# A change to a kernel

A Trainium2 kernel in raw Bass. Each change is traced through the code before it is run; then its result is given, and at the end why.

## The inputs

From the reference program:

~~~python
kernel_name = 'mk_audio_tower_d1_tok_audfeat512_r4_345cf1'
~~~

The reference program's inputs, by name, type and shape:

~~~text
x: float32 [8, 750, 80]
L0_tok_W: float32 [128, 400]
L0_tok_b: float32 [128]
L0_tok_gamma: float32 [128]
L0_tok_beta: float32 [128]
L0_ffn_fc1_w: float32 [512, 128]
L0_ffn_fc1_b: float32 [512]
L0_ffn_fc2_w: float32 [64, 512]
L0_ffn_fc2_b: float32 [64]
~~~

## The kernel

This version passes the check below. Parts that the changes do not touch are left out, as marked.

~~~python
import concourse.bass as bass
from concourse import mybir
from contextlib import ExitStack
FP32 = mybir.dt.float32
F32R = mybir.dt.float32r
FP16 = mybir.dt.float16
ALU = mybir.AluOpType
ACT = mybir.ActivationFunctionType
B, L, D = 8, 750, 80
TAPS = 5
C = 128
HID = 512
T = L - (TAPS - 1)
NP = T // 2
P = 128
EPS = 1e-5
NB = -(-NP // P)
NT = 2 * NB
ROWS = [min(P, NP - P * j) for j in range(NB)]
NPE = NP + 1
TPAD = NP + P * NB
ZW = 2 * NPE + P
PF = 2 * D
PB = PF - P
SPAN = 3
NPX = L // 2
XROWS = [min(P, NPX - P * j) for j in range(NB)]
XW = P + SPAN * PB
WPAD = D + P + SPAN * PF
X_DMAS = 5
KC = HID // P
CH = C // 2
RSQRT_STEPS = 10
LN_STEPS = 5 + RSQRT_STEPS
WARM_START = 9
WARM_NORM, WARM_Z = 12, 18
SHIFT = -64.0
def tower_kernel(nc, x, tok_w, tok_b, tok_gamma, tok_beta, fc1_w, fc1_b, fc2_w, fc2_b, consts, out):
    ctx = ExitStack()
    with ctx:
        def sb(name, shape, dt=FP32):
            return ctx.enter_context(nc.sbuf_tensor(name, shape, dt))
        def ps(name, shape, dt=FP32):
            return ctx.enter_context(nc.psum_tensor(name, shape, dt))
        def sem(name):
            return ctx.enter_context(nc.semaphore(name))
        warm = sb("warm", [P, 512], FP16)
        cst = sb("cst", [P, 2 * P])
        interp2, dup = cst[:, 0:P], cst[:, P:2 * P]
        ident = sb("ident", [P, P])[:, :]
        ident16 = sb("ident16", [P, P], FP16)
        wpad = sb("wpad", [P, WPAD])
        wb = sb("wb", [P, 2, SPAN, PB])
        bias_c = sb("bias_c", [P, 1])
        gamma_c = sb("gamma_c", [P, 1])
        beta_c = sb("beta_c", [P, 1])
        fc1_rows = sb("fc1_rows", [P, KC, C])
        fc1_bias = sb("fc1_bias", [P, KC])
        fc2_rows = sb("fc2_rows", [CH, HID])
        fc2_bias = sb("fc2_bias", [P, 1])
# ... lines 61 to 65 left out
        fc1_lo = sb("fc1_lo", [P, HID], F32R)
        fc2_hl = sb("fc2_hl", [P, KC, 2, CH], F32R)
        xin = [sb(f"xin{u}", [P, NB, XW]) for u in range(2)]
        xa_hi = [sb(f"xa_hi{u}", [P, NPX + 1], F32R) for u in range(2)]
# ... lines 70 to 107 left out
        g_hi = [sb(f"g_hi{u}", [P, KC, NPE], F32R) for u in range(2)]
        g_lo = [sb(f"g_lo{u}", [P, KC, NPE], F32R) for u in range(2)]
# ... lines 110 to 126 left out
        zt0_ps = [[bank67[:, par, :].bitcast(FP16)[:, 0:NPE] for par in range(2)],
                  [bank03[:, 2 + par, :].bitcast(FP16)[:, 0:NPE] for par in range(2)]]
        ll_ps = bank67[:, 0, 0:NPE]
        f_ps = bank03
        u_ps = bank67
        d_ps = bank45
        warm_ps = bank45[:, 1, :]
# ... lines 134 to 166 left out
        off0_ok, z_odd_ok, z_hi_odd_ok = sem("off0_ok"), sem("z_odd_ok"), sem("z_hi_odd_ok")
        z_lo_even_ok, z_even_tr = sem("z_lo_even_ok"), sem("z_even_tr")
        st2_ok = sem("st2_ok")
        off_ok = sem("off_ok")
        ln_step = sem("ln_step")
        z_ok, z_hi_ok, z_lo_ok = sem("z_ok"), sem("z_hi_ok"), sem("z_lo_ok")
        z_tr = sem("z_tr")
        zt_hi_ok, zt_lo_ok = sem("zt_hi_ok"), sem("zt_lo_ok")
        s_mm = sem("s_mm")
        e_ok = sem("e_ok")
        o_mm = sem("o_mm")
        rden_ok, h2_ok, n_ok = sem("rden_ok"), sem("h2_ok"), sem("n_ok")
        q_ok, ll2_ok, ll_hi_ok, ll_lo_ok = sem("q_ok"), sem("ll2_ok"), sem("ll_hi_ok"), sem("ll_lo_ok")
        r_ok = sem("r_ok")
        ll_tr = sem("ll_tr")
        ll_t_ok = sem("ll_t_ok")
        f_mm = sem("f_mm")
        g_ok = sem("g_ok")
        g_hi_dve, g_hi_act = sem("g_hi_dve"), sem("g_hi_act")
        g_lo_dve, g_lo_pool = sem("g_lo_dve"), sem("g_lo_pool")
        u_mm, u_ok, d_mm, o_ok = sem("u_mm"), sem("u_ok"), sem("d_mm"), sem("o_ok")
        block = ctx.enter_context(nc.Block())
        x_v = x.rearrange("b (p two) d -> b p (two d)", two=2)
        out_v = out.rearrange("b (p two) c -> b p (two c)", two=2)
        FULL = P * (NB - 1)
        def tile_cols(i):
            return (i // NB) * NP + (i % NB) * P
        @block.sync
        def _(sp):
            def load_x(b, u):
                sp.dma_start(xin[u][:, 0:NB - 1, 0:PF], x_v[b, 0:FULL, :].rearrange("(j p) n -> p j n", p=P))\
                  .then_inc(x_in[u], 16)
                sp.dma_start(xin[u][0:XROWS[-1], NB - 1, 0:PF], x_v[b, FULL:NPX, :]).then_inc(x_in[u], 16)
                for s in range(1, SPAN):
                    sp.dma_start(xin[u][:, 0:NB - 1, P + s * PB:P + (s + 1) * PB],
                                 x_v[b, s:s + FULL, P:PF].rearrange("(j p) n -> p j n", p=P)).then_inc(x_in[u], 16)
                at = x_v[b, FULL + 1:FULL + 2, P:PF].offset
                sp.dma_start(xin[u][0:ROWS[-1], NB - 1, PF:XW].rearrange("p (s n) -> p s n", n=PB),
                             bass.AP(tensor=x.tensor, offset=at, ap=[[PF, ROWS[-1]], [PF, SPAN - 1], [1, PB]]))\
                  .then_inc(x_in[u], 16)
            load_x(0, 0)
            load_x(1, 1)
            sp.dma_start(bias_c[:, :], tok_b.rearrange("(p a) -> p a", a=1)).then_inc(bias_in, 16)
            sp.wait_ge(x_tr, 1)
            load_x(2, 0)
            sp.dma_start(cst[:, :], consts[:, 0:2 * P]).then_inc(cst_in, 16)
            sp.dma_start(fc1_rows[:, :, :], fc1_w.rearrange("(k p) c -> p k c", p=P)).then_inc(fc_in, 16)
            sp.dma_start(fc2_rows[:, :], fc2_w).then_inc(fc_in, 16)
            sp.wait_ge(x_tr, 2)
            load_x(3, 1)
            for col, src in ((gamma_c, tok_gamma), (beta_c, tok_beta)):
                sp.dma_start(col[:, :], src.rearrange("(p a) -> p a", a=1)).then_inc(col_in, 16)
            for k in range(KC):
                sp.dma_start(fc1_bias[:, k:k + 1], fc1_b[P * k:P * k + P].rearrange("(p a) -> p a", a=1))\
                  .then_inc(col_in, 16)
            sp.dma_start(fc2_bias[0:CH, :], fc2_b.rearrange("(p a) -> p a", a=1)).then_inc(col_in, 16)
            with sp.Fori(2, B // 2) as i:
                for u in range(2):
                    sp.wait_ge(x_tr, 2 * i + u - 1)
                    load_x(2 * i + u, u)
            def store(b, u, turn):
                sp.wait_ge(o_ok, b + 1)
                sp.dma_start(out_v[b, 0:FULL, :].rearrange("(j p) n -> p j n", p=P),
                             o[u][:, 0:NB - 1, :, :].rearrange("p j t c -> p j (t c)"))\
                  .then_inc(out_done[u], 16)
                sp.dma_start(out_v[b, FULL:NP, :],
                             o[u][0:ROWS[-1], NB - 1, :, :].rearrange("p t c -> p (t c)"))\
                  .then_inc(out_done[u], 16)
            with sp.Fori(0, B // 2) as i:
                for u in range(2):
                    store(2 * i + u, u, i)
            for u in range(2):
                sp.wait_ge(out_done[u], 32 * (B // 2))
        @block.gpsimd
        def _(pool):
            pool.memset(shift_c[:, :], SHIFT).then_inc(cleared, 1)
            pool.memset(wpad[:, 0:D], 0.0)
            pool.memset(wpad[:, D + TAPS * D:], 0.0).then_inc(cleared, 1)
            for u in range(2):
                pool.memset(xa_hi[u][:, NPX:NPX + 1].bitcast(FP32), 0.0)
                pool.memset(xa_lo[u][:, NPX:NPX + 1].bitcast(FP32), 0.0)
                pool.memset(xb_hi[u][:, NP:NPE].bitcast(FP32), 0.0)
                pool.memset(xb_lo[u][:, NP:NPE].bitcast(FP32), 0.0)
            pool.memset(y[:, B * T:], 0.0)
            pool.memset(zt_hi[:, 2 * NPE:], 0.0)
            pool.memset(zt_lo[:, 2 * NPE:], 0.0)
            pool.memset(e[:, :, T:], 1.0)
            pool.memset(u_sb[0][:, NPE:], 0.0)
            pool.memset(u_sb[1][:, NPE:], 0.0).then_inc(r_ok, 1)
            for u in range(2):
                pool.memset(z[u][:, :, C:C + 1], 1.0).then_inc(cleared, 1)
            pool.wait_ge(folded_ok, 1)
            pool.tensor_tensor(fc2_hl[:, :, 1, :], fc2_raw.rearrange("p (k c) -> p k c", c=CH),
                               fc2_hl[:, :, 0, :].bitcast(FP32), ALU.subtract)
            pool.tensor_tensor(fc1_lo[:, :], fc1_raw, fc1_hi[:, :].bitcast(FP32), ALU.subtract)\
                .then_inc(fold_ok, 1)
            def residual(b):
                pool.wait_ge(n_ok, b + 1)
                pool.tensor_tensor(r[:, b, :, :].rearrange("p t c -> p (t c)"),
                                   h2[:, :, :].rearrange("p t c -> p (t c)"),
                                   n[:, :, :].rearrange("p t c -> p (t c)"), ALU.add).then_inc(r_ok, 1)
            with pool.Fori(0, B - 1) as b:
                residual(b)
            def split_g(b, u):
                if not (isinstance(b, int) and b < 2):
                    pool.wait_ge(u_mm, b - 1)
                for k in range(KC - 1):
                    pool.wait_ge(g_hi_act, (KC - 1) * b + k + 1)
                    pool.tensor_tensor(g_lo[u][:, k, :], g[u][:, k, :],
                                       g_hi[u][:, k, :].bitcast(FP32), ALU.subtract).then_inc(g_lo_pool, 1)
            for b in range(B):
                split_g(b, b % 2)
                if b == 4:
                    residual(B - 1)
        @block.tensor
        def _(pe):
            def keep_warm(products):
                for _ in range(products):
                    nc.tensor.matmul(warm_ps, warm[:, 0:P], warm[:, :], start=True, stop=True)
            def transpose_w(par):
                off = D * (1 - par)
                for s in range(SPAN):
                    nc.tensor.transpose(wt_ps[:, par, s, :], wpad[:, off + PF * s:off + PF * s + P], ident)
                if par == 0:
                    pe.wait_ge(wb_ok, 1)
                nc.tensor.transpose(wt_ps[0:SPAN * PB, par, SPAN, :],
                                    wb[:, par, :, :].rearrange("p s n -> p (s n)"), ident).then_inc(wt_tr, 1)
            def transpose_x(b, u, turn):
                pe.wait_ge(x_in[u], 16 * X_DMAS * (turn + 1))
                if not (isinstance(b, int) and b == 0):
                    pe.wait_ge(x_lo_ok, b)
                for j in range(NB):
                    last = nc.tensor.transpose(xa_ps[:, P * j:P * j + XROWS[j]], xin[u][0:XROWS[j], j, 0:P],
                                               ident[0:XROWS[j], 0:XROWS[j]])
                if isinstance(b, int) and b == 0:
                    last.then_inc(xa0_tr, 1)
                for j in range(NB):
                    last = nc.tensor.transpose(xb_ps[:, P * j:P * j + ROWS[j]], xin[u][0:ROWS[j], j, P:XW],
                                               ident[0:ROWS[j], 0:ROWS[j]])
                last.then_inc(x_tr, 1)
            def context_products(b, u):
                for par in range(2):
                    if not (isinstance(b, int) and b == 0):
                        pe.wait_ge(y_ok, 2 * b - 1 + par)
                    k = 0
                    for w, (xa, xb), ready in ((w_hi, (xa_hi, xb_hi), x_hi_ok), (w_hi, (xa_lo, xb_lo), x_lo_ok),
                                               (w_lo, (xa_hi, xb_hi), None)):
                        first = isinstance(b, int) and b == 0 and par == 0 and k == 0
                        if par == 0 and ready is not None and not first:
                            pe.wait_ge(ready, b + 1)
                        if ready is None and isinstance(b, int) and b == 0:
                            pe.wait_ge(w_lo_ok, par + 1)
                        for s in range(SPAN + 1):
                            if s < SPAN:
                                lhs, rhs = w[:, par, s, :], xa[u][:, s:s + NPE]
                            else:
                                if first:
                                    pe.wait_ge(x_hi_ok, 1)
                                lhs, rhs = w[0:SPAN * PB, par, s, :], xb[u][:, :]
                            last = nc.tensor.matmul(y_ps[:, par, 0:NPE], lhs, rhs,
                                                    start=(k == 0), stop=(k == 3 * (SPAN + 1) - 1))
                            k += 1
                        if first:
                            transpose_w(1)
                    last.then_inc(y_mm, 1)
                    if par == 0 and isinstance(b, int) and b == 0:
                        transpose_x(1, 1, 0)
                        pe.wait_ge(w_hi_ok, 2)
# ... lines 335 to 360 left out
            pe.wait_ge(fct_ok, 1)
            nc.tensor.matmul(fold_ps, interp2, fc1_t[:, :], start=True, stop=True).then_inc(fold_mm, 1)
            def start_attention():
                pe.wait_ge(y_ok, 2 * B)
                keep_warm(WARM_NORM)
                pe.wait_ge(x_lo_ok, B)
                for par in range(2):
                    if par == 0:
                        pe.wait_ge(h_ch_ok, 1)
                    else:
                        pe.wait_ge(h_ch_odd_ok, 1)
                    for j in range(NB):
                        at = par * NP + P * j
                        last = nc.tensor.transpose(h0_ps[:, par, j, :], h_ch[:, at:at + P], ident)
                    last.then_inc(h_even_tr if par == 0 else h_tr, 1)
                keep_warm(WARM_Z)
                pe.wait_ge(ident16_ok, 1)
                pe.wait_ge(h_ok, 1)
                pe.wait_ge(folded_ok, 1)
                for part, zs in enumerate((z_hi, z_lo)):
                    for par in range(2):
                        if part == 0:
                            pe.wait_ge(z_hi_ok if par == 0 else z_hi_odd_ok, 1)
                        else:
                            pe.wait_ge(z_lo_even_ok if par == 0 else z_lo_ok, 1)
                        for j in range(NB):
                            rows = min(P, NPE - P * j)
                            last = nc.tensor.transpose(zt0_ps[part][par][:, P * j:P * j + rows],
                                                       zs[0:rows, NB * par + j, :],
                                                       ident16[0:rows, 0:rows])
                        last.then_inc(z_even_tr if par == 0 else z_tr, 1)
            def transpose_h(b):
                pe.wait_ge(h_ch_ok, b + 1)
                pe.wait_ge(zt_hi_ok, b)
                pe.wait_ge(zt_lo_ok, b)
                if not (isinstance(b, int) and b == 1):
                    pe.wait_ge(ll_t_ok, b - 1)
                for i in range(NT):
                    at = tile_cols(i)
                    last = nc.tensor.transpose(h_ps[:, i, :], h_ch[:, at:at + P], ident)
                last.then_inc(h_tr, 1)
            def transpose_z(b):
                pe.wait_ge(z_hi_ok, b + 1)
                for part, zs in enumerate((z_hi, z_lo)):
                    if part:
                        pe.wait_ge(z_lo_ok, b + 1)
                    for i in range(NT):
                        par, j = i // NB, i % NB
                        rows = min(P, NPE - P * j)
                        at = par * NPE + P * j
                        last = nc.tensor.transpose(zt_ps[:, part, at:at + rows], zs[0:rows, i, :],
                                                   ident16[0:rows, 0:rows])
                    last.then_inc(z_tr, 1)
            def transpose_ll(b, dst):
                pe.wait_ge(ll_lo_ok, b + 1)
                for j in range(NB):
                    rows = min(P, NPE - P * j)
                    last = nc.tensor.transpose(dst[:, P * j:P * j + rows],
                                               ll_hl[0:rows, j, :, :].rearrange("p a c -> p (a c)").bitcast(FP32),
                                               ident[0:rows, 0:rows])
                last.then_inc(ll_tr, 1)
            def scores(b, i):
                at = (i // NB) * NPE + (i % NB) * P
                if not (isinstance(b, int) and b == 0 and i < 2):
                    pe.wait_ge(e_ok, NT * b + i - 1)
                for par in range(2):
                    cols = slice(par * NPE, par * NPE + NP)
                    dst = s_ps[:, i % 2, par, 0:NP]
                    nc.tensor.matmul(dst, zt_hi[:, at:at + P], zt_hi[:, cols], start=True, stop=False)
                    nc.tensor.matmul(dst, zt_hi[:, at:at + P], zt_lo[:, cols], start=False, stop=False)
                    last = nc.tensor.matmul(dst, zt_lo[:, at:at + P], zt_hi[:, cols], start=False, stop=True)
                last.then_inc(s_mm, 1)
            def attend(b, zu, i):
                par, j = i // NB, i % NB
                if j == 0:
                    if isinstance(b, int) and b == 0:
                        pe.wait_ge(y_ok, 2 * B)
                    else:
                        pe.wait_ge(h2_ok, 2 * b - 1 + par)
                for k in range(NT):
                    if i == 0:
                        pe.wait_ge(e_ok, NT * b + k + 1)
                    rows = ROWS[k % NB]
                    last = nc.tensor.matmul(o_ps[:, par, j * (C + 1):(j + 1) * (C + 1)],
                                            e[0:rows, k, tile_cols(i):tile_cols(i) + P],
                                            z[zu][0:rows, k, :], start=(k == 0), stop=(k == NT - 1))
                if j == NB - 1:
                    last.then_inc(o_mm, 1)
            def hidden(b):
                pe.wait_ge(ll_t_ok, b + 2)
                for k in range(KC):
                    if isinstance(b, int) and b == 0:
                        pe.wait_ge(e_ok, B * NT)
                    else:
                        pe.wait_ge(g_ok, KC * b - (KC - 1) + k)
                    rhs = ll_t[:, b, :]
                    nc.tensor.matmul(f_ps[:, k, 0:NPE], fc1_hi[:, P * k:P * k + P], rhs, start=True, stop=False)
                    nc.tensor.matmul(f_ps[:, k, 0:NPE], fc1_lo[:, P * k:P * k + P], rhs, start=False, stop=True)\
                      .then_inc(f_mm, 1)
            def attention(b, u, first=False, last=False):
                pe.wait_ge(zt_hi_ok, b + 1)
                pe.wait_ge(zt_lo_ok, b + 1)
                scores(b, 0)
                scores(b, 1)
                if not last:
                    transpose_h(b + 1)
                for i in range(2, NT):
                    scores(b, i)
                attend(b, u, 0)
                attend(b, u, 1)
                if last:
                    pe.wait_ge(fold_ok, 1)
                    hidden(0)
                attend(b, u, 2)
                attend(b, u, 3)
                if last:
                    hidden(1)
                else:
                    pe.wait_ge(h_ok, b + 2)
                    transpose_z(b + 1)
                attend(b, u, 4)
                if not first:
                    if not last:
                        pe.wait_ge(zt_hi_ok, b + 2)
                    transpose_ll(b - 1, ll_ps)
                attend(b, u, 5)
            start_attention()
            attention(0, 0, first=True)
            with pe.Fori(0, B // 2 - 1) as i:
                attention(2 * i + 1, 1)
                attention(2 * i + 2, 0)
            attention(B - 1, 1, last=True)
            def project(b, u):
                if isinstance(b, int) and b < 2:
                    pe.wait_ge(ll_t_ok, B)
                else:
                    pe.wait_ge(u_ok, b - 1)
                for k in range(KC):
                    if k == KC - 1:
                        pe.wait_ge(g_hi_dve, b + 1)
                    else:
                        pe.wait_ge(g_hi_act, (KC - 1) * b + k + 1)
                    lhs = fc2_hl[:, k, :, :].rearrange("p a c -> p (a c)")
                    nc.tensor.matmul(u_ps[:, u, 0:NPE], lhs, g_hi[u][:, k, :], start=(k == 0), stop=False)
                    if k == KC - 1:
                        pe.wait_ge(g_lo_dve, b + 1)
                    else:
                        pe.wait_ge(g_lo_pool, (KC - 1) * b + k + 1)
                    last = nc.tensor.matmul(u_ps[:, u, 0:NPE], lhs, g_lo[u][:, k, :], start=False, stop=(k == KC - 1))
                last.then_inc(u_mm, 1)
            def spread(b, u):
                pe.wait_ge(u_ok, b + 1)
                if isinstance(b, int) and b == 0:
                    pe.wait_ge(h2_ok, 2 * B)
                elif b > 1:
                    pe.wait_ge(o_ok, b - 1)
                for j in range(NB):
                    last = nc.tensor.matmul(d_ps[:, u, C * j:C * j + C], u_sb[u][:, P * j:P * j + P], dup,
                                            start=True, stop=True)
                last.then_inc(d_mm, 1)
            hidden(2)
            project(0, 0)
            project(1, 1)
            hidden(3)
            spread(0, 0)
            project(2, 0)
            hidden(4)
            spread(1, 1)
            project(3, 1)
            spread(2, 0)
            hidden(5)
            project(4, 0)
            pe.wait_ge(o_ok, 2)
            transpose_ll(B - 1, ll_last_ps)
            hidden(6)
            pe.wait_ge(ll_t_ok, B + 1)
            spread(3, 1)
            project(5, 1)
            spread(4, 0)
            hidden(7)
            project(6, 0)
            spread(5, 1)
            project(7, 1)
            spread(6, 0)
            spread(7, 1)
        @block.scalar
        def _(act):
            act.dma_start(ident, consts[:, 2 * P:3 * P]).then_inc(ident_in, 16)
            act.dma_start(wpad[:, D:D + TAPS * D], tok_w).then_inc(w_in, 16)
            act.wait_ge(cleared, 1)
            nc.scalar.activation(bn_half[:, :], shift_c[:, :], ACT.Exp).then_inc(table_ok, 1)
            nc.scalar.activation(ln_off[:, 0:1], shift_c[:, :], ACT.Copy).then_inc(ll_t_ok, 1)
            def weights_hi(par):
                act.wait_ge(wt_tr, par + 1)
                nc.scalar.activation(w_hi[:, par, 0:SPAN, :], wt_ps[:, par, 0:SPAN, :], ACT.Copy)
                nc.scalar.activation(w_hi[0:SPAN * PB, par, SPAN, :], wt_ps[0:SPAN * PB, par, SPAN, :], ACT.Copy)\
                  .then_inc(w_hi_ok, 1)
            def frames_hi(b, u):
                if isinstance(b, int) and b == 0:
                    act.wait_ge(xa0_tr, 1)
                    nc.scalar.activation(xa_hi[u][:, 0:NPX], xa_ps, ACT.Copy).then_inc(xa0_hi_ok, 1)
                    act.wait_ge(x_tr, 1)
                else:
                    act.wait_ge(x_tr, b + 1)
                    if not (isinstance(b, int) and b == 1):
                        act.wait_ge(y_mm, 2 * b - 2)
                    nc.scalar.activation(xa_hi[u][:, 0:NPX], xa_ps, ACT.Copy)
                nc.scalar.activation(xb_hi[u][:, 0:NP], xb_ps, ACT.Copy).then_inc(x_hi_ok, 1)
            def relu(b):
                for par in range(2):
                    act.wait_ge(y_mm, 2 * b + par + 1)
                    nc.scalar.activation(y[:, bass.ds(b * T + par * NP, NP)], y_ps[:, par, 0:NP], ACT.Relu,
                                         bias=bias_c[:, :]).then_inc(y_ok, 1)
# ... lines 574 to 584 left out
            relu(B - 1)
            nc.scalar.activation(ident16[:, :], ident, ACT.Copy).then_inc(ident16_ok, 1)
            act.wait_ge(col_in, 16 * (3 + KC))
            act.wait_ge(fct_tr, 1)
            nc.scalar.activation(fc1_t[:, :], fc1t_ps, ACT.Copy).then_inc(fct_ok, 1)
            nc.scalar.activation(fc2_hl[:, :, 0, :], fc2t_ps.rearrange("p (k c) -> p k c", c=CH), ACT.Copy)
            nc.scalar.activation(fc2_raw, fc2t_ps, ACT.Copy)
            act.wait_ge(fold_mm, 1)
            nc.scalar.activation(fc1_hi[:, :], fold_ps, ACT.Copy)
            nc.scalar.activation(fc1_raw, fold_ps, ACT.Copy).then_inc(folded_ok, 1)
            def normalise_channels(b):
                act.wait_ge(h_tr, b)
                nc.scalar.activation(h_ch[:, :], y[:, bass.ds(b * T, TPAD)], ACT.Identity,
                                     bias=bn_shift[:, :], scale=bn_scale[:, :]).then_inc(h_ch_ok, 1)
            def copy_h(b, u):
                act.wait_ge(h_tr, b + 1)
                if not (isinstance(b, int) and b < 2):
                    act.wait_ge(h2_ok, 2 * b - 2)
                nc.scalar.activation(h[u][:, :, :], h_ps, ACT.Copy).then_inc(h_ok, 1)
            def exponentials(b, i):
                act.wait_ge(s_mm, NT * b + i + 1)
                if i == 0 and not (isinstance(b, int) and b == 0):
                    act.wait_ge(o_mm, 2 * b)
                nc.scalar.activation(e[:, i, 0:T].rearrange("p (a n) -> p a n", a=2), s_ps[:, i % 2, :, 0:NP],
                                     ACT.Exp, bias=shift_c[:, :]).then_inc(e_ok, 1)
            def copy_zt_hi(b):
                act.wait_ge(z_tr, 2 * b + 1)
                if not (isinstance(b, int) and b == 0):
                    act.wait_ge(s_mm, NT * b)
                nc.scalar.activation(zt_hi[:, 0:2 * NPE], zt_ps[:, 0, 0:2 * NPE], ACT.Copy).then_inc(zt_hi_ok, 1)
            def second_norm(b):
                act.wait_ge(off_ok, b + 1)
                act.wait_ge(r_ok, b + 1)
                for i in range(NT):
                    last = nc.scalar.activation(n[:, i, :], h2[:, i, :], ACT.Identity,
                                                bias=ln_off[:, i:i + 1], scale=ln_rstd[:, i:i + 1])
                last.then_inc(n_ok, 1)
            def copy_ll(b, src):
                act.wait_ge(ll_tr, b + 2)
                nc.scalar.activation(ll_t[:, b, :], src, ACT.Copy).then_inc(ll_t_ok, 1)
            def attention(b, u, first=False, last=False):
                exponentials(b, 0)
                exponentials(b, 1)
                if not last:
                    copy_h(b + 1, 1 - u)
                for i in range(2, NT):
                    exponentials(b, i)
                if not last and not (isinstance(b, int) and b == B - 2):
                    normalise_channels(b + 2)
                if not first:
                    second_norm(b - 1)
                if not last:
                    copy_zt_hi(b + 1)
                if last:
                    gelu(0, 0)
                    gelu(1, 1)
                if not first:
                    copy_ll(b - 1, ll_ps)
            def gelu(b, u):
                for k in range(KC):
                    act.wait_ge(f_mm, KC * b + k + 1)
                    if k == 0 and not (isinstance(b, int) and b < 2):
                        act.wait_ge(g_lo_dve, b - 1)
                        act.wait_ge(g_lo_pool, (KC - 1) * (b - 1))
                    nc.scalar.activation(g[u][:, k, :], f_ps[:, k, 0:NPE], ACT.Gelu,
                                         bias=fc1_bias[:, k:k + 1]).then_inc(g_ok, 1)
                    if k == 1 and not (isinstance(b, int) and b < 2):
                        act.wait_ge(u_mm, b - 1)
                    if k > 0:
                        act.wait_ge(g_ok, KC * b + k)
                        nc.scalar.activation(g_hi[u][:, k - 1, :], g[u][:, k - 1, :], ACT.Copy)\
                          .then_inc(g_hi_act, 1)
            def start_attention():
                act.wait_ge(bn_ok, 2)
                nc.scalar.activation(h_ch[:, 0:NB * P], y[:, 0:NB * P], ACT.Identity,
                                     bias=bn_shift[:, :], scale=bn_scale[:, :]).then_inc(h_ch_ok, 1)
                for par in range(2):
                    if par == 0:
                        act.wait_ge(st_even_ok, 1)
                    else:
                        act.wait_ge(st2_ok, 1)
                    last = nc.scalar.activation(h[0][:, NB * par:NB * par + NB, :], h0_ps[:, par, :, :], ACT.Copy)
                last.then_inc(h_ok, 1)
                normalise_channels(1)
                act.wait_ge(h_ok, 1)
                act.wait_ge(off0_ok, 1)
                for i in range(NB, NT):
                    last = nc.scalar.activation(z[0][:, i, 0:C], h[0][:, i, :], ACT.Identity,
                                                bias=ln_off[:, i:i + 1], scale=ln_rstd[:, NT + i:NT + i + 1])
                last.then_inc(z_odd_ok, 1)
                act.wait_ge(z_odd_ok, 1)
                nc.scalar.activation(z_hi[:, NB:NT, :], z[0][:, NB:NT, 0:C], ACT.Copy).then_inc(z_hi_odd_ok, 1)
                act.wait_ge(z_even_tr, 1)
                nc.scalar.activation(zt_hi[:, 0:NPE], zt0_ps[0][0], ACT.Copy)
                act.wait_ge(z_tr, 1)
                nc.scalar.activation(zt_hi[:, NPE:2 * NPE], zt0_ps[0][1], ACT.Copy).then_inc(zt_hi_ok, 1)
            start_attention()
            attention(0, 0, first=True)
            with act.Fori(0, B // 2 - 2) as i:
                attention(2 * i + 1, 1)
# ... lines 685 to 687 left out
            attention(B - 1, 1, last=True)
            gelu(2, 0)
            gelu(3, 1)
            gelu(4, 0)
            second_norm(B - 1)
            gelu(5, 1)
            copy_ll(B - 1, ll_last_ps)
            gelu(6, 0)
            gelu(7, 1)
        @block.vector
        def _(dve):
# ... lines 699 to 707 left out
            def frames_lo(b, u):
                if isinstance(b, int) and b == 0:
                    dve.wait_ge(xa0_hi_ok, 1)
                else:
                    dve.wait_ge(x_hi_ok, b + 1)
                nc.vector.tensor_tensor(xa_lo[u][:, 0:NPX], xa_ps, xa_hi[u][:, 0:NPX].bitcast(FP32), ALU.subtract)
                if isinstance(b, int) and b == 0:
                    dve.wait_ge(x_hi_ok, 1)
                nc.vector.tensor_tensor(xb_lo[u][:, 0:NP], xb_ps, xb_hi[u][:, 0:NP].bitcast(FP32), ALU.subtract)\
                  .then_inc(x_lo_ok, 1)
            def channel_stats(b):
                for par in range(2):
                    dve.wait_ge(y_ok, 2 * b + par + 1)
                    nc.vector.bn_stats(bn[:, bass.ds(2 * b + par, 1), :].rearrange("p a s -> p (a s)"),
                                       y[:, bass.ds(b * T + par * NP, NP)]).then_inc(y_st, 1)
            def weights_lo(par):
                dve.wait_ge(w_hi_ok, par + 1)
                nc.vector.tensor_tensor(w_lo[:, par, 0:SPAN, :], wt_ps[:, par, 0:SPAN, :],
                                        w_hi[:, par, 0:SPAN, :].bitcast(FP32), ALU.subtract)
                nc.vector.tensor_tensor(w_lo[0:SPAN * PB, par, SPAN, :], wt_ps[0:SPAN * PB, par, SPAN, :],
                                        w_hi[0:SPAN * PB, par, SPAN, :].bitcast(FP32), ALU.subtract)\
                  .then_inc(w_lo_ok, 1)
# ... lines 730 to 742 left out
            def link(instruction):
                nonlocal at
                at = at + 1
                instruction.then_inc(bn_step, 1)
                dve.wait_ge(bn_step, at)
            dve.wait_ge(y_st, 2 * B)
            dve.wait_ge(table_ok, 1)
            dve.wait_ge(col_in, 16 * (3 + KC))
            mean, var = bn_mv[:, 0:1], bn_mv[:, 1:2]
            yk = [bn_y[:, k:k + 1] for k in range(8)]
# ... lines 753 to 770 left out
                def link(instruction):
                    nonlocal at
                    at = at + 1
                    instruction.then_inc(done, 1)
                    dve.wait_ge(done, at)
# ... lines 776 to 787 left out
            def add_attention(b, u):
                for par in range(2):
                    dve.wait_ge(o_mm, 2 * b + par + 1)
                    ov = o_ps[:, par, 0:NB * (C + 1)].rearrange("p (j c) -> p j c", c=C + 1)
                    nc.vector.reciprocal(rden[:, NB * par:NB * par + NB], ov[:, :, C]).then_inc(rden_ok, 1)
                    dve.wait_ge(rden_ok, 2 * b + par + 1)
                    if par == 0:
                        dve.wait_ge(r_ok, b + 1)
                    for j in range(NB):
                        i = NB * par + j
                        last = nc.vector.scalar_tensor_tensor(h2[:, i, :], ov[:, j, 0:C], rden[:, i:i + 1],
                                                              h[u][:, i, :], ALU.mult, ALU.add)
                    last.then_inc(h2_ok, 1)
                dve.wait_ge(h2_ok, 2 * b + 2)
                for i in range(NT):
                    last = nc.vector.bn_stats(ln[:, i, :], h2[:, i, :])
                last.then_inc(st2_ok, 1)
            def first_stats(b, u):
                dve.wait_ge(h_ok, b + 1)
                for i in range(NT):
                    last = nc.vector.bn_stats(ln[:, NT + i, :], h[u][:, i, :])
                last.then_inc(st2_ok, 1)
            def layer_norms(lo, hi, turn, stats):
                at = LN_STEPS * turn
                dve.wait_ge(st2_ok, stats)
                nc.vector.tensor_tensor(ln_dif[:, lo:hi], ln[:, lo:hi, 1], ln[:, lo:hi, 4], ALU.subtract)\
                  .then_inc(ln_step, 1)
                nc.vector.tensor_tensor(ln_sum[:, lo:hi, :], ln[:, lo:hi, 1:3], ln[:, lo:hi, 4:6], ALU.add)\
                  .then_inc(ln_step, 1)
                dve.wait_ge(ln_step, at + 1)
                nc.vector.scalar_tensor_tensor(ln_sq[:, lo:hi], ln_dif[:, lo:hi], C / 4.0, ln_dif[:, lo:hi],
                                               ALU.mult, ALU.mult).then_inc(ln_step, 1)
                dve.wait_ge(ln_step, at + 3)
                nc.vector.scalar_tensor_tensor(ln_var[:, lo:hi], ln_sq[:, lo:hi], C * EPS, ln_sum[:, lo:hi, 1],
                                               ALU.add, ALU.add).then_inc(ln_step, 1)
                nc.vector.tensor_scalar(ln_mean[:, lo:hi], ln_sum[:, lo:hi, 0], 0.5, None, ALU.mult)\
                  .then_inc(ln_step, 1)
                dve.wait_ge(ln_step, at + 5)
                rsqrt(ln_rstd[:, lo:hi], ln_var[:, lo:hi], [ln_y[:, k, lo:hi] for k in range(7)],
                      float(C) ** 0.5, ln_step, at + 5)
            def second_offsets():
                nc.vector.scalar_tensor_tensor(ln_off[:, :], ln_mean[:, 0:NT], -1.0, ln_rstd[:, 0:NT],
                                               ALU.mult, ALU.mult).then_inc(off_ok, 1)
# ... lines 831 to 857 left out
            def copy_zt_lo(b):
                if not (isinstance(b, int) and b == 0):
                    dve.wait_ge(s_mm, NT * b)
                dve.wait_ge(z_tr, 2 * b + 2)
                nc.vector.tensor_copy(zt_lo[:, 0:2 * NPE], zt_ps[:, 1, 0:2 * NPE]).then_inc(zt_lo_ok, 1)
            def attention(b, u, first=False, last=False):
                if not first:
                    add_attention(b - 1, 1 - u)
                if not last:
                    first_stats(b + 1, 1 - u)
                layer_norms(NT if first else 0, NT if last else 2 * NT, b + 1, 2 * b + 2 if not last else 2 * B - 1)
                if not first:
                    second_offsets()
                if not last:
                    first_norm(b + 1, 1 - u)
                if not first:
                    band(b - 1)
                if not last:
                    copy_zt_lo(b + 1)
            def start_attention():
                nc.vector.tensor_scalar(h_ch[:, NB * P:], y[:, NB * P:TPAD], bn_scale[:, :], bn_shift[:, :],
                                        ALU.mult, ALU.add).then_inc(h_ch_odd_ok, 1)
                for par in range(2):
                    dve.wait_ge(h_even_tr if par == 0 else h_tr, 1)
                    for j in range(NB):
                        last = nc.vector.bn_stats(ln[:, NT + NB * par + j, :], h0_ps[:, par, j, :])
                    last.then_inc(st_even_ok if par == 0 else st2_ok, 1)
                layer_norms(NT, 2 * NT, 0, 1)
                nc.vector.scalar_tensor_tensor(ln_off[:, :], ln_mean[:, NT:], -1.0, ln_rstd[:, NT:],
                                               ALU.mult, ALU.mult).then_inc(off0_ok, 1)
                dve.wait_ge(h_ok, 1)
                for i in range(NB):
                    last = nc.vector.tensor_scalar(z[0][:, i, 0:C], h[0][:, i, :], ln_mean[:, NT + i:NT + i + 1],
                                                   ln_rstd[:, NT + i:NT + i + 1], ALU.subtract, ALU.mult)
                last.then_inc(z_ok, 1)
                dve.wait_ge(z_ok, 1)
                nc.vector.tensor_copy(z_hi[:, 0:NB, :], z[0][:, 0:NB, 0:C]).then_inc(z_hi_ok, 1)
                dve.wait_ge(z_hi_ok, 1)
                nc.vector.tensor_tensor(z_lo[:, 0:NB, :], z[0][:, 0:NB, 0:C], z_hi[:, 0:NB, :], ALU.subtract)\
                  .then_inc(z_lo_even_ok, 1)
                dve.wait_ge(z_hi_odd_ok, 1)
                nc.vector.tensor_tensor(z_lo[:, NB:NT, :], z[0][:, NB:NT, 0:C], z_hi[:, NB:NT, :], ALU.subtract)\
                  .then_inc(z_lo_ok, 1)
                dve.wait_ge(z_even_tr, 2)
                nc.vector.tensor_copy(zt_lo[:, 0:NPE], zt0_ps[1][0])
                dve.wait_ge(z_tr, 2)
                nc.vector.tensor_copy(zt_lo[:, NPE:2 * NPE], zt0_ps[1][1]).then_inc(zt_lo_ok, 1)
            dve.wait_ge(bn_ok, 2)
            start_attention()
            attention(0, 0, first=True)
            with dve.Fori(0, B // 2 - 1) as i:
                attention(2 * i + 1, 1)
                attention(2 * i + 2, 0)
            attention(B - 1, 1, last=True)
            def split_g(b, u):
                if not (isinstance(b, int) and b < 2):
                    dve.wait_ge(u_mm, b - 1)
                dve.wait_ge(g_ok, KC * b + KC)
                k = KC - 1
                nc.vector.tensor_copy(g_hi[u][:, k, :], g[u][:, k, :]).then_inc(g_hi_dve, 1)
                dve.wait_ge(g_hi_dve, b + 1)
                nc.vector.tensor_tensor(g_lo[u][:, k, :], g[u][:, k, :], g_hi[u][:, k, :].bitcast(FP32),
                                        ALU.subtract).then_inc(g_lo_dve, 1)
            def band_change(b, u):
                dve.wait_ge(u_mm, b + 1)
                if not (isinstance(b, int) and b < 2):
                    dve.wait_ge(d_mm, b - 1)
                dve.wait_ge(ll_t_ok, b + 2)
                nc.vector.scalar_tensor_tensor(u_sb[u][:, 0:NPE], u_ps[:, u, 0:NPE], fc2_bias[:, :],
                                               ll_t[:, b, :].bitcast(FP32), ALU.add, ALU.subtract)\
                  .then_inc(u_ok, 1)
            def finish(b, u):
                dve.wait_ge(d_mm, b + 1)
                dve.wait_ge(r_ok, b + 2)
                if b >= 2:
                    dve.wait_ge(out_done[u], 32 * (b // 2))
                dv = d_ps[:, u, 0:NB * C].rearrange("p (j c) -> p j c", c=C)
                rv = r[:, b, :, :]
                for par in range(2):
                    last = nc.vector.tensor_tensor(o[u][:, :, par, :], dv, rv[:, NB * par:NB * par + NB, :],
                                                   ALU.add)
                last.then_inc(o_ok, 1)
            split_g(0, 0)
            split_g(1, 1)
            add_attention(B - 1, 1)
            split_g(2, 0)
            band_change(0, 0)
            band_change(1, 1)
            layer_norms(0, NT, B + 1, 2 * B)
            second_offsets()
            split_g(3, 1)
            finish(0, 0)
            band_change(2, 0)
            finish(1, 1)
            split_g(4, 0)
            band_change(3, 1)
            finish(2, 0)
            band(B - 1)
            split_g(5, 1)
            band_change(4, 0)
            finish(3, 1)
            split_g(6, 0)
            band_change(5, 1)
            finish(4, 0)
            split_g(7, 1)
            band_change(6, 0)
            finish(5, 1)
            band_change(7, 1)
            finish(6, 0)
            finish(7, 1)
_INS = ['x', 'L0_tok_W', 'L0_tok_b', 'L0_tok_gamma', 'L0_tok_beta', 'L0_ffn_fc1_w', 'L0_ffn_fc1_b',
        'L0_ffn_fc2_w', 'L0_ffn_fc2_b']
def _shape_constants():
    import numpy as np
    pos = np.linspace(0.0, 1.0, C, dtype=np.float32) * np.float32(CH - 1)
    i0 = np.clip(np.floor(pos).astype(np.int32), 0, CH - 2)
    w = pos - i0.astype(np.float32)
    a = np.zeros((C, CH), np.float32)
    a[np.arange(C), i0] += np.float32(1.0) - w
    a[np.arange(C), i0 + 1] += w
    half = np.zeros((CH, C), np.float32)
    half[np.arange(C) // 2, np.arange(C)] = 0.5
    return np.concatenate([a, a, np.concatenate([half, half], 0), np.eye(P, dtype=np.float32)], 1)
def kernel(**inputs):
    import numpy as _np
    import concourse.bacc as _bacc
    from concourse import mybir as _mybir
    from concourse.bass_utils import run_bass_kernel_spmd as _run
    nc = _bacc.Bacc("TRN2", target_bir_lowering=False, num_devices=1)
    arrays, args = {}, []
    for name in _INS:
        arrays[f"in_{name}"] = _np.ascontiguousarray(inputs[name])
    arrays["in_consts"] = _shape_constants()
    for name, a in arrays.items():
        args.append(nc.dram_tensor(name, a.shape, _mybir.dt.from_np(a.dtype), kind="ExternalInput").ap())
    args.append(nc.dram_tensor("out", (B, T, C), _mybir.dt.float32, kind="ExternalOutput").ap())
    tower_kernel(nc, *args)
    r = _run(nc, [arrays], core_ids=[0])
    return r.results[0]["out"]
~~~

## The check

Each version is built for the chip and then run in the instruction-level simulator with its race detector on. The run must end, and the outputs must be finite and agree with the reference within bounds. A version can fail by a data race, a semaphore race, a deadlock, NaN or inf, wrong values, a read of memory that it has not written, or a refusal by the build. The simulator fills memory that was never written with NaN and refuses most reads of bytes that still belong to an earlier tile. The race detector takes semaphore waits and drains, with what follows from them, as order. Queue order serves between TensorE's matmuls and transposes, except in the row-tile case below; on another engine it does not order a compute instruction's write after an earlier compute instruction's read, whatever the distance. It also counts as data races, when nothing orders them, two engines on one PSUM bank and 32-partition quadrant, reads included; two matmuls from different row tiles of one tiling mode into one bank and quadrant; and two Pool instructions in which different Q7 cores both read or both write the same 16 partitions, the cores being counted from each operand's start partition. A wait on an engine's compute instruction covers its earlier compute instructions. Most reads of SBUF or PSUM bytes last written under another tensor's name are refused, padding included.

## Change 1, to the kernel above

~~~diff
--- before.py
+++ after.py
@@ -34,6 +34,7 @@
 LN_STEPS = 5 + RSQRT_STEPS
 WARM_START = 9
 WARM_NORM, WARM_Z = 12, 18
+WHOLE = 2
 SHIFT = -64.0
 def tower_kernel(nc, x, tok_w, tok_b, tok_gamma, tok_beta, fc1_w, fc1_b, fc2_w, fc2_b, consts, out):
     ctx = ExitStack()
@@ -182,8 +183,8 @@
         ll_t_ok = sem("ll_t_ok")
         f_mm = sem("f_mm")
         g_ok = sem("g_ok")
-        g_hi_dve, g_hi_act = sem("g_hi_dve"), sem("g_hi_act")
-        g_lo_dve, g_lo_pool = sem("g_lo_dve"), sem("g_lo_pool")
+        g_hi_last, g_hi_act = sem("g_hi_last"), sem("g_hi_act")
+        g_lo_last, g_lo_pool = sem("g_lo_last"), sem("g_lo_pool")
         u_mm, u_ok, d_mm, o_ok = sem("u_mm"), sem("u_ok"), sem("d_mm"), sem("o_ok")
         block = ctx.enter_context(nc.Block())
         x_v = x.rearrange("b (p two) d -> b p (two d)", two=2)
@@ -270,13 +271,16 @@
             def split_g(b, u):
                 if not (isinstance(b, int) and b < 2):
                     pool.wait_ge(u_mm, b - 1)
-                for k in range(KC - 1):
-                    pool.wait_ge(g_hi_act, (KC - 1) * b + k + 1)
-                    pool.tensor_tensor(g_lo[u][:, k, :], g[u][:, k, :],
-                                       g_hi[u][:, k, :].bitcast(FP32), ALU.subtract).then_inc(g_lo_pool, 1)
+                for k in range(KC if b == WHOLE else KC - 1):
+                    if k < KC - 1:
+                        pool.wait_ge(g_hi_act, (KC - 1) * b + k + 1)
+                    else:
+                        pool.wait_ge(g_hi_last, b + 1)
+                    pool.tensor_tensor(g_lo[u][:, k, :], g[u][:, k, :], g_hi[u][:, k, :].bitcast(FP32),
+                                       ALU.subtract).then_inc(g_lo_pool if k < KC - 1 else g_lo_last, 1)
             for b in range(B):
                 split_g(b, b % 2)
-                if b == 4:
+                if b == 5:
                     residual(B - 1)
         @block.tensor
         def _(pe):
@@ -457,6 +461,24 @@
                     nc.tensor.matmul(f_ps[:, k, 0:NPE], fc1_hi[:, P * k:P * k + P], rhs, start=True, stop=False)
                     nc.tensor.matmul(f_ps[:, k, 0:NPE], fc1_lo[:, P * k:P * k + P], rhs, start=False, stop=True)\
                       .then_inc(f_mm, 1)
+            def project(b, u):
+                if isinstance(b, int) and b < 2:
+                    pe.wait_ge(ll_t_ok, B)
+                else:
+                    pe.wait_ge(u_ok, b - 1)
+                for k in range(KC):
+                    if k == KC - 1:
+                        pe.wait_ge(g_hi_last, b + 1)
+                    else:
+                        pe.wait_ge(g_hi_act, (KC - 1) * b + k + 1)
+                    lhs = fc2_hl[:, k, :, :].rearrange("p a c -> p (a c)")
+                    nc.tensor.matmul(u_ps[:, u, 0:NPE], lhs, g_hi[u][:, k, :], start=(k == 0), stop=False)
+                    if k == KC - 1:
+                        pe.wait_ge(g_lo_last, b + 1)
+                    else:
+                        pe.wait_ge(g_lo_pool, (KC - 1) * b + k + 1)
+                    last = nc.tensor.matmul(u_ps[:, u, 0:NPE], lhs, g_lo[u][:, k, :], start=False, stop=(k == KC - 1))
+                last.then_inc(u_mm, 1)
             def attention(b, u, first=False, last=False):
                 pe.wait_ge(zt_hi_ok, b + 1)
                 pe.wait_ge(zt_lo_ok, b + 1)
@@ -472,6 +494,8 @@
                     pe.wait_ge(fold_ok, 1)
                     hidden(0)
                 attend(b, u, 2)
+                if last:
+                    transpose_ll(b - 1, ll_ps)
                 attend(b, u, 3)
                 if last:
                     hidden(1)
@@ -479,9 +503,10 @@
                     pe.wait_ge(h_ok, b + 2)
                     transpose_z(b + 1)
                 attend(b, u, 4)
-                if not first:
-                    if not last:
-                        pe.wait_ge(zt_hi_ok, b + 2)
+                if last:
+                    project(0, 0)
+                elif not first:
+                    pe.wait_ge(zt_hi_ok, b + 2)
                     transpose_ll(b - 1, ll_ps)
                 attend(b, u, 5)
             start_attention()
@@ -490,24 +515,6 @@
                 attention(2 * i + 1, 1)
                 attention(2 * i + 2, 0)
             attention(B - 1, 1, last=True)
-            def project(b, u):
-                if isinstance(b, int) and b < 2:
-                    pe.wait_ge(ll_t_ok, B)
-                else:
-                    pe.wait_ge(u_ok, b - 1)
-                for k in range(KC):
-                    if k == KC - 1:
-                        pe.wait_ge(g_hi_dve, b + 1)
-                    else:
-                        pe.wait_ge(g_hi_act, (KC - 1) * b + k + 1)
-                    lhs = fc2_hl[:, k, :, :].rearrange("p a c -> p (a c)")
-                    nc.tensor.matmul(u_ps[:, u, 0:NPE], lhs, g_hi[u][:, k, :], start=(k == 0), stop=False)
-                    if k == KC - 1:
-                        pe.wait_ge(g_lo_dve, b + 1)
-                    else:
-                        pe.wait_ge(g_lo_pool, (KC - 1) * b + k + 1)
-                    last = nc.tensor.matmul(u_ps[:, u, 0:NPE], lhs, g_lo[u][:, k, :], start=False, stop=(k == KC - 1))
-                last.then_inc(u_mm, 1)
             def spread(b, u):
                 pe.wait_ge(u_ok, b + 1)
                 if isinstance(b, int) and b == 0:
@@ -519,7 +526,6 @@
                                             start=True, stop=True)
                 last.then_inc(d_mm, 1)
             hidden(2)
-            project(0, 0)
             project(1, 1)
             hidden(3)
             spread(0, 0)
@@ -530,12 +536,12 @@
             spread(2, 0)
             hidden(5)
             project(4, 0)
+            hidden(6)
             pe.wait_ge(o_ok, 2)
             transpose_ll(B - 1, ll_last_ps)
-            hidden(6)
+            project(5, 1)
             pe.wait_ge(ll_t_ok, B + 1)
             spread(3, 1)
-            project(5, 1)
             spread(4, 0)
             hidden(7)
             project(6, 0)
@@ -637,14 +643,15 @@
                     copy_zt_hi(b + 1)
                 if last:
                     gelu(0, 0)
-                    gelu(1, 1)
                 if not first:
                     copy_ll(b - 1, ll_ps)
+                if last:
+                    gelu(1, 1)
             def gelu(b, u):
                 for k in range(KC):
                     act.wait_ge(f_mm, KC * b + k + 1)
                     if k == 0 and not (isinstance(b, int) and b < 2):
-                        act.wait_ge(g_lo_dve, b - 1)
+                        act.wait_ge(g_lo_last, b - 1)
                         act.wait_ge(g_lo_pool, (KC - 1) * (b - 1))
                     nc.scalar.activation(g[u][:, k, :], f_ps[:, k, 0:NPE], ACT.Gelu,
                                          bias=fc1_bias[:, k:k + 1]).then_inc(g_ok, 1)
@@ -654,6 +661,10 @@
                         act.wait_ge(g_ok, KC * b + k)
                         nc.scalar.activation(g_hi[u][:, k - 1, :], g[u][:, k - 1, :], ACT.Copy)\
                           .then_inc(g_hi_act, 1)
+                if b == WHOLE:
+                    act.wait_ge(g_ok, KC * b + KC)
+                    nc.scalar.activation(g_hi[u][:, KC - 1, :], g[u][:, KC - 1, :], ACT.Copy)\
+                      .then_inc(g_hi_last, 1)
             def start_attention():
                 act.wait_ge(bn_ok, 2)
                 nc.scalar.activation(h_ch[:, 0:NB * P], y[:, 0:NB * P], ACT.Identity,
@@ -914,10 +925,10 @@
                     dve.wait_ge(u_mm, b - 1)
                 dve.wait_ge(g_ok, KC * b + KC)
                 k = KC - 1
-                nc.vector.tensor_copy(g_hi[u][:, k, :], g[u][:, k, :]).then_inc(g_hi_dve, 1)
-                dve.wait_ge(g_hi_dve, b + 1)
+                nc.vector.tensor_copy(g_hi[u][:, k, :], g[u][:, k, :]).then_inc(g_hi_last, 1)
+                dve.wait_ge(g_hi_last, b + 1)
                 nc.vector.tensor_tensor(g_lo[u][:, k, :], g[u][:, k, :], g_hi[u][:, k, :].bitcast(FP32),
-                                        ALU.subtract).then_inc(g_lo_dve, 1)
+                                        ALU.subtract).then_inc(g_lo_last, 1)
             def band_change(b, u):
                 dve.wait_ge(u_mm, b + 1)
                 if not (isinstance(b, int) and b < 2):
@@ -939,12 +950,11 @@
                 last.then_inc(o_ok, 1)
             split_g(0, 0)
             split_g(1, 1)
+            band_change(0, 0)
             add_attention(B - 1, 1)
-            split_g(2, 0)
-            band_change(0, 0)
-            band_change(1, 1)
             layer_norms(0, NT, B + 1, 2 * B)
             second_offsets()
+            band_change(1, 1)
             split_g(3, 1)
             finish(0, 0)
             band_change(2, 0)
~~~

### Trace

1. The hunks in order.
- `WHOLE = 2` is added.
- `g_hi_dve` and `g_lo_dve` become `g_hi_last` and `g_lo_last`.
- Pool `split_g` runs k = 0..3 for b = 2, its k = 3 waiting `g_hi_last` and incrementing `g_lo_last`. `residual(B - 1)` moves from after b = 4 to after b = 5.
- PE: the definition of `project` moves up. In the last attention, `transpose_ll` (bank67 half 0) goes after `attend` 2 and `project(0, 0)` (bank67 half 0) after `attend` 4.
- PE tail: `project(0, 0)` is removed. `hidden(6)` precedes `transpose_ll(7)`, and `project(5, 1)` precedes the wait `ll_t_ok` 9.
- ACT: `copy_ll(6)` goes between `gelu(0)` and `gelu(1)`. `gelu(2)` gains a copy to `g_hi[0][:, 3, :]` that increments `g_hi_last`.
- DVE: semaphores renamed, `split_g(2, 0)` removed, `band_change(0, 0)` moved ahead of `add_attention(7)`, `band_change(1, 1)` moved after `second_offsets`.

2. Does the last attention still run through? PE issues `hidden(0)` before `attend` 2, so f_mm reaches 4 and ACT can run `gelu(0)`. `transpose_ll(6, ll_ps)` needs ll_lo_ok 7 from DVE's `band(6)`, which waits on nothing that comes later on PE in the printed lines (band itself is partly left out). `copy_ll(6)` raises ll_t_ok to 1 + 7 = 8. `project(0, 0)` waits `ll_t_ok, B` = 8, so its write of bank67 half 0 follows ACT's read of `ll_ps`. It needs g_hi_act 1..3 from `gelu(0)`, g_lo_pool 1..3 from Pool, and g_hi_last 1 and g_lo_last 1 from DVE `split_g(0)`. That last one waits g_ok 4. No cycle.

3. Does `band_change(0, 0)` ahead of `add_attention(7)` block? It waits u_mm 1, given by `project(0, 0)`, which precedes `attend` 5 and needs no h2 of batch 7. Its other wait is ll_t_ok 2. `add_attention(7)` then waits o_mm 15 and 16. `attend` 3 needs h2_ok 14, from `add_attention(6)`, already done. Closed.

4. Data order of the new ACT copy into `g_hi[0][:, 3, :]` at b = 2. Earlier readers are DVE's subtract of b = 0, covered by `act.wait_ge(g_lo_last, b - 1)` = 1, and PE's project(0), covered by u_mm 1 at k = 1. Its source is covered by `act.wait_ge(g_ok, KC * b + KC)` = 12. Pool's k = 3 subtract reads SBUF only, has the same operand forms as its k < 3 instructions, and waits g_hi_last 3. DVE's next write to these bytes, b = 4, waits u_mm 3. These accesses close, provided the counts of the `_last` semaphores mean what their waiters think.

5. Who increments `g_hi_last`? DVE for b = 0 and 1, ACT for b = 2, DVE for b = 3..7. Is DVE's b = 3 increment after ACT's? `split_g(3, 1)` waits `g_ok` 16, reached by the last Gelu of `gelu(3)`, which stands after ACT's b = 2 copy; a wait on a compute instruction covers the earlier compute instructions of that engine. That side is ordered.

6. Is ACT's b = 2 increment after DVE's b = 1 increment? What ACT waits for on the way to its copy:
- `act.wait_ge(g_lo_last, b - 1)` = 1: only DVE's b = 0 subtract.
- `g_lo_pool` 3: Pool's b = 0 parts.
- `u_mm` 1: `project(0, 0)`, which itself waits only g_hi_last 1 and g_lo_last 1.
- `f_mm` 9..12: `hidden(2)`, which waits ll_t_ok 4 and `g_ok, KC * b - (KC - 1) + k` = 5..8. Those are ACT's own Gelus.
- `g_ok` 10, 11 and 12: its own.

PE issues `hidden(2)` before `project(1, 1)`, so the PE wait for g_hi_last 2 comes after it. In the moved order, the PE instructions before `hidden(2)` are attends, whose waits reach `add_attention(6)`, which DVE issues before `split_g(0)`. Nothing in this list comes from `split_g(1, 1)` on DVE.

7. Could DVE's b = 1 copy be forced early some other way? `split_g(1, 1)` waits g_ok 8, then does `.then_inc(g_hi_last, 1)`. From g_ok 8 on, ACT may proceed with `gelu(2)` while DVE has not yet made that copy. So ACT's increment can bring the count from 1 to 2. Then `pe.wait_ge(g_hi_last, b + 1)` in `project(1, 1)`, and DVE's own `dve.wait_ge(g_hi_last, b + 1)` = 2, can each be met by ACT's b = 2 increment in place of DVE's b = 1. Under the old semaphore only DVE incremented, so a count of 2 named one instruction; that no longer holds.

8. Does `g_lo_last` suffer likewise? Pool's b = 2 increment follows its wait g_hi_last 3, which requires all of DVE 0, DVE 1 and ACT 2 on g_hi_last. DVE's b = 1 subtract comes after that copy, and its g_lo_last increment is later still. Pool waits for no such increment: u_mm 1 and g_hi_act 7..9 do not supply it. So Pool's b = 2 and DVE's b = 1 increments are unordered too, and `project(1, 1)` waiting g_lo_last 2 and `gelu(3)` waiting g_lo_last 2 may be met by either.

9. Would likely timing hide it? Pool's and ACT's increments need a whole `hidden(2)` and four Gelus, so in a plain run DVE probably goes first and values would come out right. The detector judges by order from waits, not by the simulated time, so the absent order is still seen.

10. The rest of the tail. `project(2, 0)` waits 3 on both semaphores, supplied by ACT and Pool. `gelu(4)` waits g_lo_last 3. Pool `split_g(5)` before `residual(7)` needs `gelu(5)`, hence `hidden(5)`, `spread(2)` and u_ok 3; `finish(7)` alone needs r_ok 9. `hidden(6)` needs g_ok 21..24 from `gelu(5)`, and `copy_ll(7)` then waits for `transpose_ll(7)`, which PE reaches after o_ok 2. No deadlock in the printed lines.

11. Weighing: data accesses and progress close, but sharing `g_hi_last` between DVE and ACT leaves DVE's second increment unordered against ACT's, and `g_lo_last` repeats the fault with Pool. The first to be met is the g_hi_last wait for 2, so a semaphore race is the forecast; a data race on `g_hi[1][:, 3, :]` would only be its consequence.

Verdict before the run: it fails with a semaphore race (chance of passing: 10 in 100).

### Result

The version failed with a semaphore race.

~~~text
SemaphoreRace: Activation (I-1763) increments semaphore 168:g_hi_last from 2 to 3 and is not ordered after DVE (I-2439)'s wait for it >= 2, which can be met by DVE (I-2437) (incremented it to 2) and also by this update: on hardware the wait may pass after either.
~~~

## Trying a fix

Step 6 found it: ACT's `g_hi_last` update 2 to 3 (I-1763) lacks order after DVE's I-2437 or I-2439's wait. ACT needs `g_lo_last` 2 first. Likewise, DVE's b = 3 `g_lo_last` update lacks order after Pool's b = 2; DVE must wait for 3. Step 8's race closes through `g_hi_last` 3.

~~~diff
--- before.py
+++ after.py
@@ -663,4 +663,5 @@
                           .then_inc(g_hi_act, 1)
                 if b == WHOLE:
+                    act.wait_ge(g_lo_last, b)
                     act.wait_ge(g_ok, KC * b + KC)
                     nc.scalar.activation(g_hi[u][:, KC - 1, :], g[u][:, KC - 1, :], ACT.Copy)\
@@ -924,4 +925,6 @@
                 if not (isinstance(b, int) and b < 2):
                     dve.wait_ge(u_mm, b - 1)
+                if b == WHOLE + 1:
+                    dve.wait_ge(g_lo_last, b)
                 dve.wait_ge(g_ok, KC * b + KC)
                 k = KC - 1
~~~

The increments of both shared semaphores now form one chain: DVE 0, DVE 1, ACT or Pool 2, DVE 3. ACT's new wait needs only `gelu(1)` and `split_g(1, 1)`. DVE's needs `gelu(2)` and Pool's b = 2 part, which require nothing DVE issues after `split_g(1, 1)`, so no cycle appears. The residual risk is a fault in the moved tail that the first race hid, particularly around the left-out `band` and `ll_last_ps`. Chance of passing: 90 in 100.

The patched version passed the check.

The run confirms that the two waits together pass, on the simulator and not on a chip; it does not show that either is needed alone. The patch cures the fault and keeps the moved slice. It gives up overlap: ACT's b = 2 copy waits for DVE's b = 1 subtract, and DVE's b = 3 copy for Pool's subtract. The second wait could stand just before DVE's subtract, since only `g_lo_last` needs it there. The reported race alone did not require `g_lo_last` 2: by the rule below, a wait of ACT for `g_hi_last` 2 would order it too, but would leave Pool's b = 2 increment unordered against DVE's b = 1 subtract. Neither variant was run.

## Why change 1 failed

The deciding rule of the race detector is this: an increment that a wait did not count is safe if it is ordered after that wait, or after the increments the wait counted. It races when it is ordered after neither and the wait can also be met by it in place of an increment the wait counted. Before the change `g_hi_dve` and `g_lo_dve` were incremented by DVE alone, in its own order, so each count named one instruction.

On a chip, an early ACT increment would let DVE's subtract run before its copy is visible; the Trainium skill's Vector page says DRAIN does not protect such a read. Whether ACT could really get there first is not run.

The trace in hindsight. Steps 6 and 7 decided it.

Step 6 holds three slips. "`g_ok` 10, 11 and 12" leaves out 9: `act.wait_ge(g_ok, KC * b + k)` gives 9, 10, 11 and the added wait gives 12. "waits only g_hi_last 1 and g_lo_last 1" is wrong: `project(0, 0)` also waits `ll_t_ok` 8 and `g_hi_act` and `g_lo_pool` 1 to 3. "the PE instructions before `hidden(2)` are attends" is also wrong: `hidden(0)`, `hidden(1)`, `transpose_ll(6)` and `project(0, 0)` stand there too, though none of their waits comes from `split_g(1, 1)`. None of the three alters the finding.

Step 9's guess that DVE goes first fits the run. Step 8's fault on `g_lo_last` is not named by the message. Step 8 also stops at the count of 2: `project(2, 0)` and `gelu(4)` wait for 3, which DVE's b = 3 increment could have supplied in place of Pool's. So step 10's "supplied by ACT and Pool" is not assured for `g_lo_last` in the unpatched version. The patched version orders both pairs. Step 2 leans on `band` and calls it partly left out; none of its definition is printed.

To carry over. When work on one slice moves to another engine but keeps a shared count, check that each increment is ordered after every wait for a lower value, or after the increments which that wait counted, not only that the totals add up.
